# A change to a kernel

A Trainium2 kernel in Tile for eight cores. Each change is traced through the code before it is run; then its result is given, and at the end why.

## The inputs

From the reference program:

~~~python
kernel_name = 'mk_decoder_postln_d1_seqx_r2_18be3a'
~~~

The reference program's inputs, by name, type and shape, before any split over the cores:

~~~text
x: bfloat16 [16, 256, 2048]
ctx_4096: bfloat16 [16, 256, 2048]
L0_ffn_W_base: bfloat16 [2048, 2048]
L0_ffn_gate_W: bfloat16 [8, 2048]
L0_ffn_A: bfloat16 [8, 8, 2048]
L0_ffn_B: bfloat16 [8, 2048, 8]
~~~

## The kernel

This version passes the check below. Lines that stand in the diff are not repeated here, as marked.

~~~python
import contextlib
import ml_dtypes
import numpy as np
from concourse import bass, mybir
from concourse import replica_groups as rg
from concourse.libnrt import PhysicalAddress
BF = mybir.dt.bfloat16
F32 = mybir.dt.float32
U32 = mybir.dt.uint32
ACTF = mybir.ActivationFunctionType
ALU = mybir.AluOpType
AX = mybir.AxisListType
L = 2048
# ... lines 14 to 20 stand in the diff
    return {
        "x": (ax, None, None),
        "ctx_4096": (ax, None, None),
        "L0_ffn_W_base": (ax, None),
        "L0_ffn_B": (None, ax, None),
    }
def dft_tables():
    n1 = np.arange(128)
    d1 = np.zeros((128, 128))
    d1[:, 0] = 1.0
    d1[:, 1] = np.cos(np.pi * n1)
    for k in range(1, 64):
        d1[:, 2 * k] = np.cos(2 * np.pi * k * n1 / 128)
        d1[:, 2 * k + 1] = -np.sin(2 * np.pi * k * n1 / 128)
# ... lines 35 to 42 stand in the diff
            if s == 0:
                ent = [(0, 0), (1024, 0)]
                ent += [(128 * k2, t) for k2 in range(1, 8) for t in (0, 1)]
                ent += [(64 + 128 * k2, t) for k2 in range(8) for t in (0, 1)]
            else:
                ent = [(s + 128 * k2, t) for k2 in range(16) for t in (0, 1)]
            for m, (k, im) in enumerate(ent):
                o = 32 * j + m
                k1 = k % 128
                mult = 1.0 if k in (0, 1024) else 2.0
                real_slot = {0: 0, 64: 1}.get(k1)
                for n2 in range(16):
                    th = 2 * np.pi * k * n2 / L
                    c, sn = np.cos(th), np.sin(th)
                    if real_slot is not None:
                        fwd[g, n2 * 8 + real_slot, o] = -sn if im else c
                        inv[g, o, n2 * 8 + real_slot] = mult * (-sn if im else c) / L
                    else:
                        fwd[g, n2 * 8 + 2 * j, o] = -sn if im else c
                        fwd[g, n2 * 8 + 2 * j + 1, o] = c if im else sn
                        inv[g, o, n2 * 8 + 2 * j] = mult * (-sn if im else c) / L
                        inv[g, o, n2 * 8 + 2 * j + 1] = mult * (c if im else sn) / L
                for bi, b in enumerate(BLAGS):
                    th = 2 * np.pi * k * b / L
                    c, sn = np.cos(th), np.sin(th)
                    cb = 0.5
                    if real_slot is not None:
                        terms = [(real_slot, c, c)]
                    else:
                        terms = [(2 * j, c, c), (2 * j + 1, sn, sn)]
# ... lines 73 to 82 stand in the diff
def route(arm, src, dst):
    base = arm.logical - arm.logical % 8
    ps = rg.logical_to_physical_core_id(base + src, arm.node_id_4)
    pd = rg.logical_to_physical_core_id(base + dst, arm.node_id_4)
    return PhysicalAddress.from_phys(pd, node_id=arm.node_id_4), rg.get_dma_mask_from_physical(ps, pd)
def kernel(tc, ins, outs):
    nc = tc.nc
    groups = [list(range(8))]
    x = ins["x"][:].flatten_outer_dims()
    ctx = ins["ctx_4096"][:].flatten_outer_dims()
    wb, gate, la, lb = (ins[k] for k in ("L0_ffn_W_base", "L0_ffn_gate_W", "L0_ffn_A", "L0_ffn_B"))
    outv = outs[0][:].flatten_outer_dims().rearrange("(r t p) d -> r t p d", r=8, t=4)
    land = nc.dram_tensor("land", [3, 8, 128, L], BF)
    wland = nc.dram_tensor("wland", [8, 2, 128, L], BF)
    bland = nc.dram_tensor("bland", [8, 128, 256], BF)
    wdram = nc.dram_tensor("wdram", [2, 128, L], BF)
# ... lines 99 to 115 stand in the diff
        cpool = pool(name="const", bufs=1)
        k4 = pool(name="k4", bufs=6)
        small = pool(name="small", bufs=4)
# ... lines 119 to 130 stand in the diff
        ident, d1, i1, fwd, zw, gw8, gw0, inv = consts
        xr = [cpool.tile([128, L], BF, name=f"xr{t}") for t in range(4)]
        def ld(eng, out, in_):
            eng.dma_start(out=out, in_=in_)
        cload = lambda eng, i: ld(eng, consts[i][:], tab_dram[i][:])
        ld(nc.sync, xr[0][:], x[0:128, :])
        cload(nc.scalar, 0)
        ld(nc.scalar, xr[1][:], x[128:256, :])
        cload(nc.sync, 1)
        cload(nc.sync, 3)
        bn = cpool.tile([128, 2, 8, 8], BF, name="bn")
        wn = [t4("wn0"), t4("wn1")]
        ld(nc.scalar, wn[0][:], wb[0:128, :])
        ld(nc.sync, wn[1][:], wb[128:256, :])
        for ot in range(2):
            ld(nc.scalar, bn[:, ot], lb[:, ot * 128:(ot + 1) * 128, :].rearrange("e o r -> o e r"))
        ld(nc.scalar, xr[2][:], x[256:384, :])
        cload(nc.sync, 4)
        ld(nc.sync, xr[3][:], x[384:512, :])
        for i in (2, 5, 6, 7):
            cload(nc.sync, i)
        eps_t = cpool.tile([128, 1], F32, name="eps_t")
        nc.vector.memset(eps_t[:], EPS)
        iota8 = cpool.tile([128, 8], F32, name="iota8")
        nc.gpsimd.iota(iota8[:], pattern=[[1, 8]], base=0, channel_multiplier=0, allow_small_or_imprecise_dtypes=True)
        warm = sm("warm", 2)
        nc.scalar.activation(warm[:, 0:1], eps_t[:], ACTF.Ln)
        nc.scalar.activation(warm[:, 1:2], eps_t[:], ACTF.Exp)
        def transposes(which, src_of, n, dst_of, rows=128):
            for i0 in range(0, n, 8):
                m = min(8, n - i0)
                ps = bank(which, BF)
# ... lines 163 to 180 stand in the diff
            for ot in range(2):
                wt = t4("wt")
                wv = wt[:].rearrange("p (k o) -> p k o", k=16)
                yield from transposes(ppm, lambda k: wn[ot][:, k * 128:(k + 1) * 128], 16, lambda a, b: wv[:, a:b, :])
# ... lines 185 to 192 stand in the diff
                    wland[:].rearrange("r t p f -> r (t p) f"), wdram[:].rearrange("t p f -> (t p) f"),
                    remote_sem=cc.sems[0], repeat="R p f -> S R p f")
# ... lines 195 to 202 stand in the diff
            yield from transposes(ppm, lambda k: ga[:72, k * 128:(k + 1) * 128], 16, lambda a, b: gaT[:, a:b, :], rows=72)
        def square_sum(st, c, src):
            junk = small.tile([128, 512], BF, name="junk", tag="junk", bufs=2)
            out = junk[:]
            if len(src.shape) == 3:
                out = out.rearrange("p (n m) -> p n m", m=src.shape[2])
            charge("a", 512 * 0.833 + 160)
            nc.scalar.activation(out, src, ACTF.Square, accum_out=st[:, 1, c:c + 1])
        def ln_stats(st):
            r = sm("lnr", 8)
            nc.vector.reduce_sum(r[:, 0:2], st[:], axis=AX.X)
            nc.vector.tensor_scalar(r[:, 2:4], r[:, 0:2], 1.0 / L, None, ALU.mult)
            nc.vector.scalar_tensor_tensor(r[:, 4:5], r[:, 2:3], r[:, 2:3], r[:, 3:4], ALU.mult, ALU.subtract)
            nc.vector.tensor_scalar(r[:, 5:6], r[:, 4:5], -1.0, 0.0, ALU.mult, ALU.max)
            nc.scalar.activation(r[:, 6:7], r[:, 5:6], ACTF.Ln, bias=eps_t[:])
            nc.scalar.activation(r[:, 7:8], r[:, 6:7], ACTF.Exp, scale=-0.5)
            charge("v", 500)
            charge("a", 200)
            return r
# ... lines 222 to 390 stand in the diff
            for i in range(2):
                cn = t4("cn")
                r0 = b * 256 + i * 128
                ld(nc.sync, cn[:], ctx[r0:r0 + 128, :])
                yield from transposes(ppm, lambda k: cn[:, k * 128:(k + 1) * 128], 16, lambda a, c: cT[:, a:c, i * 128:(i + 1) * 128])
        def attn_stream(b):
            x1 = xr[2 * b:2 * b + 2]
# ... lines 398 to 423 stand in the diff
                for h in range(4):
                    ps = bank(ppm)
# ... lines 426 to 437 stand in the diff
            x2T = cpool.tile([128, L], BF, name="x2T", tag="x2T", bufs=2)
            tv = x2T[:].rearrange("p (i r) -> p i r", i=16)
            yield from transposes(ppm, lambda k: x2[:, k * 128:(k + 1) * 128], 16, lambda a, c: tv[:, a:c, :])
# ... lines 441 to 449 stand in the diff
            nc.vector.max_index(ix[:], m8[:], ls[:, 64:72])
            nc.vector.tensor_copy(fx[:, 0:2], ix[:, 0:2])
            nc.vector.tensor_scalar(fx[:, 2:3], m8[:, 1:2], m8[:, 0:1], None, ALU.subtract)
            nc.scalar.activation(fx[:, 3:4], fx[:, 2:3], ACTF.Exp)
            nc.vector.tensor_scalar(fx[:, 4:5], fx[:, 3:4], 0.5, 0.5, ALU.mult, ALU.add)
            nc.vector.reciprocal(fx[:, 5:6], fx[:, 4:5])
            nc.vector.tensor_tensor(fx[:, 6:7], fx[:, 5:6], fx[:, 3:4], ALU.mult)
            nc.vector.tensor_scalar(wd[:, 0:8], iota8[:], fx[:, 0:1], fx[:, 5:6], ALU.is_equal, ALU.mult)
            nc.vector.tensor_scalar(wd[:, 8:16], iota8[:], fx[:, 1:2], fx[:, 6:7], ALU.is_equal, ALU.mult)
            nc.vector.tensor_tensor(wd[:, 0:8], wd[:, 0:8], wd[:, 8:16], ALU.add)
            hw = small.tile([128, 128], BF, name="hw", tag="hw", bufs=2)
            nc.vector.memset(hw[:, 64:128], 0.0)
            nc.vector.tensor_tensor(
                hw[:, 0:64].rearrange("p (e r) -> p e r", e=8),
                ls[:, 0:64].rearrange("p (e r) -> p e r", e=8),
# ... lines 465 to 471 stand in the diff
        def ffn_cols(t, hs):
            x2 = xr[t]
            x2T, hw, hT, st = ffn_state[t]
# ... lines 475 to 493 stand in the diff
            n = L // pieces
# ... lines 495 to 501 stand in the diff
                for arm in tc.SwitchCoreId([mybir.EngineType.Pool], n=128):
                    rank = arm.logical % 8
                    if rank == 0:
                        if t == 0:
                            cc.wait_entry_barrier(synchronizes=[land[:], land3[:]])
                        tot = sum(route(arm, r, 0)[1].bit_count() for r in range(1, 8))
                    else:
                        pa, mask = route(arm, rank, 0)
                        to = dict(pid=pa.pnc, routing_id=pa.rid, dma_engine_mask=mask)
                    if t < 3:
                        if rank == 0:
                            cc.wait_inc(cc.sems[t], tot, acquire=[land[t]])
                            nc.gpsimd.dma_start(out=outv[1:8, t], in_=land[t, 1:8])
                        else:
                            cc.remote_dma(land[t, rank], xr[t][:], remote_sem=cc.sems[t], **to)
                        continue
                    for p in range(pieces):
                        sl = slice(p * n, (p + 1) * n)
                        sem = cc.sems[3 + p]
                        if rank == 0:
                            cc.wait_inc(sem, tot, acquire=[land3[:, :, sl]])
# ... lines 523 to 563 stand in the diff
~~~

## The check

Each version is built for the chip and then run in the instruction-level simulator with its race detector on. The run must end, and the outputs must be finite and agree with the reference within bounds. A version can fail by a data race, a semaphore race, a deadlock, NaN or inf, wrong values, a read of memory that it has not written, or a refusal by the build. The simulator fills memory that was never written with NaN and refuses most reads of bytes that still belong to an earlier tile. Tile gives a tile its slot at its first write; tiles of one tag take their slots in the order in which the code first writes them, while other ready work may be reordered; a deadlock over slots is found when the kernel is built.

## Change 1, to the kernel above

~~~diff
--- before.py
+++ after.py
@@ -14,7 +14,8 @@
 EPS = 1e-5
 LN2 = 0.6931471805599453
 NPS = 5
-SKEW = 30000
+NST = 3
+W_AT = 65000.0
 BLAGS = [0, 8, 1, 2, 3, 4, 5, 6, 7]
 def input_shard_spec():
     ax = ("core_a", "core_b", "hbm")
@@ -35,8 +36,8 @@
     fwd = np.zeros((16, 128, 128))
     inv = np.zeros((16, 128, 128))
     zw = np.zeros((16, 128, 72))
-    gw8 = np.zeros((16, 128, 128))
-    gw0 = np.zeros((16, 128, 128))
+    gw8 = np.zeros((8, 128, 128))
+    gw0 = np.zeros((8, 128, 128))
     for g in range(16):
         for j in range(4):
             s = 4 * g + j
@@ -73,10 +74,10 @@
                     for q, zv, gv in terms:
                         if bi == 0:
                             zw[g, o, 64 + q] = mult * zv / L
-                            gw0[g, 8 * g + q, o] = cb * gv
+                            gw0[g % 8, 8 * g + q, o] = cb * gv
                         else:
                             zw[g, o, (bi - 1) * 8 + q] = mult * zv / L
-                            gw8[g, 64 * (g % 2) + (bi - 1) * 8 + q, o] = cb * gv
+                            gw8[g // 2, 64 * (g % 2) + (bi - 1) * 8 + q, o] = cb * gv
     part = lambda t: np.ascontiguousarray(t.transpose(1, 0, 2)).reshape(128, -1)
     tabs = [np.eye(128), d1, d1.T.copy(), part(fwd), part(zw), part(gw8), part(gw0), part(inv)]
     return [np.ascontiguousarray(t).astype(ml_dtypes.bfloat16) for t in tabs]
@@ -99,17 +100,65 @@
     bdram = nc.dram_tensor("bdram", [128, 256], BF)
     tabs = dft_tables()
     tab_dram = [nc.inline_tensor(t, name=f"tab{i}") for i, t in enumerate(tabs)]
-    load = {"a": 0.0, "v": 0.0}
+    clock = {"pe": 0.0, "a": 0.0, "v": 0.0}
+    ring = {}
+    done = set()
+    class Stream:
+        def __init__(self, gen, ready=0.0):
+            self.gen, self.ready, self.now, self.end, self.need, self.eng = gen, ready, ready, ready, None, "pe"
+            self.ring, self.open, self.bank = None, [], 0.0
+    cur = [None]
+    def pe(ns):
+        s = cur[0]
+        clock["pe"] = max(clock["pe"], s.ready, s.bank) + ns
+        s.bank = 0.0
+        s.now = clock["pe"] + 180
+        s.end = max(s.end, s.now)
     def charge(who, ns):
-        load[who] += ns
+        s = cur[0]
+        clock[who] = max(clock[who], s.now) + ns
+        s.end = max(s.end, clock[who] + 100)
+    def chain(who, ns):
+        charge(who, ns)
+        cur[0].now = clock[who] + 60
     def cp(out, in_, n, bf=False):
         ca, cv = n * 0.833 + 60, n * (0.521 if bf else 1.042) + 65
-        if load["a"] + ca <= load["v"] + cv:
+        now = cur[0].now
+        if max(clock["a"], now) + ca <= max(clock["v"], now) + cv:
             charge("a", ca)
             nc.scalar.activation(out, in_, ACTF.Copy)
         else:
             charge("v", cv)
             nc.vector.tensor_copy(out, in_)
+    def run(streams):
+        live = list(streams)
+        def start(s):
+            t = max(clock[s.eng], s.ready)
+            if s.ring and s.eng == "pe" and not s.open:
+                t = max(t, ring[s.ring][0][0])
+            return t
+        while live:
+            able = [s for s in live if s.need is None or s.need in done]
+            t0 = min(start(s) for s in able)
+            s = next(s for s in able if start(s) <= t0 + 150)
+            cur[0] = s
+            s.need, s.eng = None, "pe"
+            try:
+                r = next(s.gen)
+            except StopIteration:
+                live.remove(s)
+                r = "B"
+            if r != "hold":
+                for rec in s.open:
+                    rec[0] = s.end
+                s.open = []
+            if r in ("B", "a", "v"):
+                s.ready = s.end
+                if r != "B":
+                    s.eng = r
+            elif isinstance(r, tuple):
+                s.need = r[0]
+                s.ready = max(s.end, r[1] if len(r) > 1 else 0.0)
     stack = contextlib.ExitStack()
     with stack:
         pool = lambda **kw: stack.enter_context(tc.tile_pool(**kw))
@@ -119,12 +168,17 @@
         pps = pool(name="pps", bufs=NPS, space=bass.MemoryType.PSUM)
         ppm = pool(name="ppm", bufs=8 - NPS, space=bass.MemoryType.PSUM)
         early = contextlib.ExitStack()
-        k8 = early.enter_context(tc.tile_pool(name="k8", bufs=1))
-        mid = early.enter_context(tc.tile_pool(name="mid", bufs=2))
+        fpool = early.enter_context(tc.tile_pool(name="fft", bufs=1))
+        ring.update({id(pps): [[0.0] for i in range(NPS)], id(ppm): [[0.0] for i in range(8 - NPS)]})
         def t4(name):
             return k4.tile([128, L], BF, name=name, tag="r4")
-        def bank(which, dtype=F32):
-            return which.tile([128, 512 if dtype == F32 else 1024], dtype, name="bk", tag="bk")
+        def bank(which, dtype=F32, name="bk"):
+            s, r = cur[0], ring[id(which)]
+            s.ring = id(which)
+            s.bank = max(s.bank, r.pop(0)[0])
+            r.append([1e12])
+            s.open.append(r[-1])
+            return which.tile([128, 512 if dtype == F32 else 1024], dtype, name=name, tag="bk")
         def sm(name, n, dtype=F32):
             return small.tile([128, n], dtype, name=name, tag=name)
         consts = [cpool.tile([128, t.shape[1]], BF, name=f"c{i}") for i, t in enumerate(tabs)]
@@ -163,18 +217,15 @@
                 v = ps[:, :m * 128].rearrange("p (i r) -> p i r", i=m)[:, :, :rows]
                 for i in range(m):
                     nc.tensor.transpose(v[:, i, :], src_of(i0 + i), ident[:rows, :rows])
+                pe(66 * m)
                 cp(dst_of(i0, i0 + m), v, m * rows, bf=True)
-                yield 66 * m
-        wfull = [cpool.tile([128, 17, 512], BF, name=f"wfull{j}") for j in range(3)]
+                yield "B" if i0 + 8 >= n else None
+        wfull = [cpool.tile([128, 4, 16, 128], BF, name=f"wfull{j}") for j in range(3 if NST == 3 else 4)]
+        bfull = cpool.tile([128, 8, 256], BF, name="bfull")
         gaT = cpool.tile([128, 16, 72], BF, name="gaT")
         def w_load(j, tile):
             for h in range(2):
-                r = 2 * j + h
-                sl = slice(256 * h, 256 * h + 256)
-                for ot in range(2):
-                    o = 256 * h + 128 * ot
-                    ld(nc.sync, tile[:, 0:16, o:o + 128], wland[r, ot].rearrange("p (k o) -> p k o", k=16))
-                ld(nc.sync, tile[:, 16, sl], bland[r])
+                ld(nc.gpsimd, tile[:, 2 * h:2 * h + 2].rearrange("p t k o -> p t (k o)"), wland[2 * j + h].rearrange("t p f -> p t f"))
         def w_stream():
             bmine = cpool.tile([128, 256], BF, name="bmine")
             nc.gpsimd.memset(bmine[64:128, :], 0.0)
@@ -185,8 +236,9 @@
                 ld(nc.sync, wdram[ot], wt[:])
                 ps = bank(ppm, BF)
                 nc.tensor.transpose(ps[:64, 0:128], bn[:, ot].rearrange("o e r -> o (e r)"), ident[:])
+                pe(66)
                 cp(bmine[0:64, ot * 128:(ot + 1) * 128], ps[:64, 0:128], 128, bf=True)
-                yield 66
+                yield
             ld(nc.sync, bdram[:], bmine[:])
             with tc.collective(replica_groups=groups, shared_outs=[wland[:], bland[:]], sems=2) as cc:
                 iw = cc.remote_dma_broadcast_einops(
@@ -195,8 +247,11 @@
                 ib = cc.remote_dma_broadcast_einops(bland[:], bdram[:], remote_sem=cc.sems[1], repeat="R p f -> S R p f")
                 cc.wait_inc(cc.sems[0], iw, acquire=[wland[:]])
                 cc.wait_inc(cc.sems[1], ib, acquire=[bland[:]])
-            for j in range(3):
+            ld(nc.gpsimd, bfull[:], bland[:].rearrange("r p o -> p r o"))
+            for j in range(len(wfull)):
                 w_load(j, wfull[j])
+            yield
+        def ga_stream():
             ga = t4("ga")
             ld(nc.sync, ga[:64, :], la[:, :, :].rearrange("e r d -> (e r) d"))
             ld(nc.sync, ga[64:72, :], gate[:, :])
@@ -222,169 +277,164 @@
         def normalize(r, ap, n=L):
             nc.vector.tensor_scalar(ap, ap, r[:, 2:3], r[:, 7:8], ALU.subtract, ALU.mult)
             charge("v", n * 0.26 + 65)
-        def fft_stream(b):
-            F = k8.tile([128, 16, 256], BF, name="F", tag=f"F{b}")
-            S2 = k8.tile([128, 16, 256], BF, name="S2", tag="S")
-            VT = k8.tile([128, 9, 256], BF, name="VT", tag="V")
-            two = range(2)
-            rows = [slice(i * 128, (i + 1) * 128) for i in two]
-            xT = [t4("xT") for i in two]
-            for i in two:
-                xv = xr[2 * b + i][:].rearrange("p (n m) -> p m n", m=16)
-                tv = xT[i][:].rearrange("p (i r) -> p i r", i=16)
-                yield from transposes(pps, lambda k: xv[:, k, :], 16, lambda a, c: tv[:, a:c, :])
-            S1 = [None] * 2
-            for i in two:
-                S1[i] = t4("S1")
-                sv = S1[i][:].rearrange("p (g n q) -> p n g q", g=16, n=16)
-                for h in range(4):
-                    ps = bank(pps)
-                    for k in range(4):
-                        n2 = 4 * h + k
-                        nc.tensor.matmul(ps[:, k * 128:(k + 1) * 128], xT[i][:, n2 * 128:(n2 + 1) * 128], d1[:], start=True, stop=True)
-                    cp(sv[:, 4 * h:4 * h + 4], ps[:].rearrange("p (n g q) -> p n g q", n=4, g=16), 512)
-                    yield 300
-            for i in two:
-                yield from transposes(pps, lambda g: S1[i][:, g * 128:(g + 1) * 128], 16, lambda a, c: S2[:, a:c, rows[i]])
+        def fft_stream(t):
+            k = t % NST
+            xt = xr[t]
+            wide = lambda name, dtype=BF: fpool.tile([128, 2304 if dtype == BF else 1152], dtype, name=name, tag=f"w{k}", bufs=2)
+            nine = lambda name: fpool.tile([128, 9, 128], BF, name=name, tag=f"m{k}", bufs=3)
+            F = fpool.tile([128, 16, 128], BF, name="F", tag=f"F{k}")
+            xT = wide("xT")
+            xv = xt[:].rearrange("p (n m) -> p m n", m=16)
+            tv = xT[:, 0:L].rearrange("p (i r) -> p i r", i=16)
+            yield from transposes(pps, lambda j: xv[:, j, :], 16, lambda a, c: tv[:, a:c, :])
+            S1 = wide("S1")
+            sv = S1[:, 0:L].rearrange("p (g n q) -> p n g q", g=16, n=16)
+            for h in range(4):
+                ps = bank(pps)
+                for j in range(4):
+                    nc.tensor.matmul(ps[:, j * 128:(j + 1) * 128], tv[:, 4 * h + j, :], d1[:], start=True, stop=True)
+                pe(264)
+                cp(sv[:, 4 * h:4 * h + 4], ps[:].rearrange("p (n g q) -> p n g q", n=4, g=16), 512)
+                yield "B" if h == 3 else None
+            S2w = wide("S2")
+            S2 = S2w[:, 0:L].rearrange("p (g r) -> p g r", g=16)
+            yield from transposes(pps, lambda g: S1[:, g * 128:(g + 1) * 128], 16, lambda a, c: S2[:, a:c, :])
             sq = S2
-            for h in range(8):
+            for h in range(4):
                 ps = bank(pps)
-                for k in range(2):
-                    g = 2 * h + k
-                    nc.tensor.matmul(ps[:, k * 256:(k + 1) * 256], fwd[:, g * 128:(g + 1) * 128], S2[:, g, :], start=True, stop=True)
-                gs = slice(2 * h, 2 * h + 2)
-                cp(F[:, gs, :], ps[:].rearrange("p (g r) -> p g r", g=2), 512)
-                if load["a"] + 490 < load["v"] + 335:
+                pv = ps[:].rearrange("p (g r) -> p g r", g=4)
+                for j in range(4):
+                    g = 4 * h + j
+                    nc.tensor.matmul(pv[:, j, :], fwd[:, g * 128:(g + 1) * 128], S2[:, g, :], start=True, stop=True)
+                pe(264)
+                gs = slice(4 * h, 4 * h + 4)
+                cp(F[:, gs, :], pv, 512)
+                now = cur[0].now
+                if max(clock["a"], now) + 490 < max(clock["v"], now) + 335:
                     charge("a", 490)
-                    nc.scalar.activation(sq[:, gs, :], ps[:].rearrange("p (g r) -> p g r", g=2), ACTF.Square)
+                    nc.scalar.activation(sq[:, gs, :], pv, ACTF.Square)
                 else:
                     charge("v", 335)
                     nc.vector.tensor_tensor(sq[:, gs, :], F[:, gs, :], F[:, gs, :], ALU.mult)
-                yield 500
-            C = [None] * 2
-            ZT = [None] * 2
-            Zr = [None] * 2
-            for i in two:
-                Zr[i] = mid.tile([128, 9, 128], BF, name="Zr", tag="m2a")
-                zb = bank(pps)
-                for h in range(2):
-                    za = bank(pps)
-                    for k in range(8):
-                        g = 8 * h + k
-                        lhs = sq[:, g, rows[i]]
-                        nc.tensor.matmul(za[:, k * 64:(k + 1) * 64], lhs, zw[:, g * 72:g * 72 + 64], start=True, stop=True)
-                        nc.tensor.matmul(zb[:, g * 8:(g + 1) * 8], lhs, zw[:, g * 72 + 64:g * 72 + 72], start=True, stop=True)
-                    cp(Zr[i][:, 1:9, h * 64:(h + 1) * 64].rearrange("p b (g q) -> p g b q", g=8), za[:].rearrange("p (g b q) -> p g b q", g=8, b=8), 512)
-                    yield 500
-                cp(Zr[i][:, 0, :], zb[:, :128], 128)
-                yield 100
-            for i in two:
-                ZT[i] = mid.tile([128, 9, 128], BF, name="ZT", tag="m2b")
-                yield from transposes(pps, lambda j: Zr[i][:, j, :], 9, lambda a, c: ZT[i][:, a:c, :])
-            rs = [None] * 2
-            T1 = [None] * 2
-            for i in two:
-                C = mid.tile([128, 9, 128], F32, name="C", tag="C", bufs=1)
-                Cf = C[:].rearrange("p b a -> p (b a)")
-                for j0 in range(0, 9, 3):
-                    ps = bank(pps)
-                    for j in range(3):
-                        nc.tensor.matmul(ps[:, j * 128:(j + 1) * 128], ZT[i][:, j0 + j, :], i1[:], start=True, stop=True)
-                    cp(Cf[:, j0 * 128:(j0 + 3) * 128], ps[:, 0:384], 384)
-                    yield 250
-                A, B = Cf[:, 0:256], Cf[:, 256:1152]
-                m8, v = sm("m8", 24), sm("v8", 8)
-                nc.vector.max(m8[:, 8:16], B)
-                nc.vector.max(m8[:, 0:8], A)
-                nc.vector.tensor_copy(m8[:, 16:24], m8[:, 8:16])
-                nc.vector.max(v[:], m8[:])
-                nv = sm("nv", 2)
-                nc.vector.tensor_scalar(nv[:, 0:1], v[:, 0:1], -1.0, None, ALU.mult)
-                nc.vector.tensor_scalar(nv[:, 1:2], v[:, 0:1], -1.0, LN2, ALU.mult, ALU.add)
-                E = mid.tile([128, 1152], BF, name="E", tag="E", bufs=1)
-                nc.scalar.activation(E[:, 256:1152], B, ACTF.Exp, bias=nv[:, 1:2])
-                nc.scalar.activation(E[:, 0:256], A, ACTF.Exp, bias=nv[:, 0:1])
-                charge("a", 1152 * 0.833 + 200)
-                T1[i] = mid.tile([128, 9, 128], BF, name="T1", tag="T1")
-                T2 = mid.tile([128, 9, 128], BF, name="T2", tag="T2", bufs=1)
-                zs = sm("zs", 2)
-                for c, (T, vi, op) in enumerate(((T1[i], 6, ALU.is_ge), (T2, 7, ALU.is_gt))):
-                    nc.vector.scalar_tensor_tensor(T[:].rearrange("p b a -> p (b a)"), Cf, v[:, vi:vi + 1], E[:], op, ALU.mult, accum_out=zs[:, c:c + 1])
-                r = rs[i] = sm("rz", 4)
-                W = T1[i]
-                nc.vector.tensor_tensor(W[:], T1[i][:], T2[:], ALU.add)
-                nc.vector.tensor_scalar(r[:, 0:1], zs[:, 0:1], zs[:, 1:2], 0.5, ALU.add, ALU.mult)
-                nc.vector.reciprocal(r[:, 1:2], r[:, 0:1])
-                nc.vector.scalar_tensor_tensor(r[:, 2:3], W[:, 0, 0:1], 0.5, r[:, 1:2], ALU.mult, ALU.mult)
-                nc.vector.tensor_scalar(r[:, 2:3], r[:, 2:3], 1.0, None, ALU.add)
-                nc.vector.memset(W[:, 0, 0:1], 0.0)
-                charge("v", 6300)
-                xs = xr[2 * b + i]
-                nc.vector.tensor_scalar(xs[:], xs[:], r[:, 2:3], None, ALU.mult)
+                yield "B" if h == 3 else None
+            Zr = nine("Zr")
+            zb = bank(pps)
+            for h in range(2):
+                za = bank(pps)
+                for j in range(8):
+                    g = 8 * h + j
+                    nc.tensor.matmul(za[:, j * 64:(j + 1) * 64], sq[:, g, :], zw[:, g * 72:g * 72 + 64], start=True, stop=True)
+                    nc.tensor.matmul(zb[:, g * 8:(g + 1) * 8], sq[:, g, :], zw[:, g * 72 + 64:g * 72 + 72], start=True, stop=True)
+                pe(500)
+                cp(Zr[:, 1:9, h * 64:(h + 1) * 64].rearrange("p b (g q) -> p g b q", g=8), za[:].rearrange("p (g b q) -> p g b q", g=8, b=8), 512)
+                if h == 1:
+                    cp(Zr[:, 0, :], zb[:, :128], 128)
+                yield "hold" if h == 0 else "B"
+            ZT = nine("ZT")
+            yield from transposes(pps, lambda j: Zr[:, j, :], 9, lambda a, c: ZT[:, a:c, :])
+            C = wide("C", F32)
+            for j0 in range(0, 9, 3):
+                ps = bank(pps)
+                for j in range(3):
+                    nc.tensor.matmul(ps[:, j * 128:(j + 1) * 128], ZT[:, j0 + j, :], i1[:], start=True, stop=True)
+                pe(198)
+                cp(C[:, j0 * 128:(j0 + 3) * 128], ps[:, 0:384], 384)
+                yield "v" if j0 == 6 else None
+            A, B = C[:, 0:256], C[:, 256:1152]
+            m8, v = sm("m8", 24), sm("v8", 8)
+            nc.vector.max(m8[:, 8:16], B)
+            chain("v", 1000)
+            yield "v"
+            nc.vector.max(m8[:, 0:8], A)
+            nc.vector.tensor_copy(m8[:, 16:24], m8[:, 8:16])
+            nc.vector.max(v[:], m8[:])
+            nv = sm("nv", 2)
+            nc.vector.tensor_scalar(nv[:, 0:1], v[:, 0:1], -1.0, None, ALU.mult)
+            nc.vector.tensor_scalar(nv[:, 1:2], v[:, 0:1], -1.0, LN2, ALU.mult, ALU.add)
+            chain("v", 1100)
+            E = nine("E")
+            Ef = E[:].rearrange("p b a -> p (b a)")
+            nc.scalar.activation(Ef[:, 256:1152], B, ACTF.Exp, bias=nv[:, 1:2])
+            nc.scalar.activation(Ef[:, 0:256], A, ACTF.Exp, bias=nv[:, 0:1])
+            chain("a", 1152 * 0.833 + 200)
+            yield "v"
+            zs = sm("zs", 2)
+            T1, T2 = nine("T1"), nine("T2")
+            for c, (T, vi, op) in enumerate(((T1, 6, ALU.is_ge), (T2, 7, ALU.is_gt))):
+                nc.vector.scalar_tensor_tensor(T[:].rearrange("p b a -> p (b a)"), C[:], v[:, vi:vi + 1], Ef, op, ALU.mult, accum_out=zs[:, c:c + 1])
+                chain("v", 1300)
+                yield "v"
+            r = sm("rz", 4)
+            W = T1
+            nc.vector.tensor_tensor(W[:], T1[:], T2[:], ALU.add)
+            nc.vector.tensor_scalar(r[:, 0:1], zs[:, 0:1], zs[:, 1:2], 0.5, ALU.add, ALU.mult)
+            nc.vector.reciprocal(r[:, 1:2], r[:, 0:1])
+            nc.vector.scalar_tensor_tensor(r[:, 2:3], W[:, 0, 0:1], 0.5, r[:, 1:2], ALU.mult, ALU.mult)
+            nc.vector.memset(W[:, 0, 0:1], 0.0)
+            nc.vector.tensor_scalar(r[:, 2:3], r[:, 2:3], 1.0, None, ALU.add)
+            chain("v", 1400)
+            yield "B"
+            nc.vector.tensor_scalar(xt[:], xt[:], r[:, 2:3], None, ALU.mult)
+            charge("v", 600)
+            wT = nine("wT")
+            yield from transposes(pps, lambda j: W[:, j, :], 9, lambda a, c: wT[:, a:c, :])
+            Vr = nine("Vr")
+            vv = Vr[:, 1:9, :].rearrange("p h (g b q) -> p b (h g) q", g=2, b=8)
+            for j0 in (1, 5, 0):
+                ps = bank(pps)
+                for j in range(4 if j0 else 1):
+                    nc.tensor.matmul(ps[:, j * 128:(j + 1) * 128], wT[:, j0 + j, :], d1[:], start=True, stop=True)
+                if j0:
+                    pe(264)
+                    cp(vv[:, j0 - 1:j0 + 3], ps[:].rearrange("p (b g q) -> p b g q", b=4, g=16), 512)
+                else:
+                    pe(66)
+                    cp(Vr[:, 0, :], ps[:, 0:128], 128)
+                yield None if j0 else "B"
+            VT = nine("VT")
+            yield from transposes(pps, lambda j: Vr[:, j, :], 9, lambda a, c: VT[:, a:c, :])
+            Y = F
+            for h in range(4):
+                ps = bank(pps)
+                pv = ps[:].rearrange("p (g r) -> p g r", g=4)
+                for j in range(4):
+                    g = 4 * h + j
+                    p8, c8 = 64 * (g % 2), (g // 2) * 128
+                    p0, c0 = 64 * (g // 8), (g % 8) * 128
+                    nc.tensor.matmul(pv[:, j, :], gw8[p8:p8 + 64, c8:c8 + 128], VT[p8:p8 + 64, 1 + g // 2, :], start=True, stop=False)
+                    nc.tensor.matmul(pv[:, j, :], gw0[p0:p0 + 64, c0:c0 + 128], VT[p0:p0 + 64, 0, :], start=False, stop=True)
+                pe(528)
+                gs = slice(4 * h, 4 * h + 4)
+                nc.vector.tensor_tensor(Y[:, gs, :], F[:, gs, :], pv, ALU.mult)
                 charge("v", 600)
-                yield 1500
-            wT = [None] * 2
-            for i in two:
-                wT[i] = mid.tile([128, 9, 128], BF, name="wT", tag="m2b")
-                yield from transposes(pps, lambda j: T1[i][:, j, :], 9, lambda a, c: wT[i][:, a:c, :])
-            Vr = [None] * 2
-            for i in two:
-                Vr[i] = mid.tile([128, 9, 128], BF, name="Vr", tag="m2a")
-                vv = Vr[i][:, 1:9, :].rearrange("p h (g b q) -> p b (h g) q", g=2, b=8)
-                for j0 in (1, 5, 0):
-                    ps = bank(pps)
-                    for j in range(4 if j0 else 1):
-                        nc.tensor.matmul(ps[:, j * 128:(j + 1) * 128], wT[i][:, j0 + j, :], d1[:], start=True, stop=True)
-                    if j0:
-                        cp(vv[:, j0 - 1:j0 + 3], ps[:].rearrange("p (b g q) -> p b g q", b=4, g=16), 512)
-                    else:
-                        cp(Vr[i][:, 0, :], ps[:, 0:128], 128)
-                    yield 250
-            for i in two:
-                yield from transposes(pps, lambda j: Vr[i][:, j, :], 9, lambda a, c: VT[:, a:c, rows[i]])
-            Y = F
-            for h in range(8):
+                yield "B" if h == 3 else None
+            U = wide("U")
+            uv = U[:, 0:L].rearrange("p (n g q) -> p g n q", g=16, n=16)
+            for h in range(4):
                 ps = bank(pps)
-                for k in range(2):
-                    g = 2 * h + k
-                    o = ps[:, k * 256:(k + 1) * 256]
-                    nc.tensor.matmul(o, gw8[:, g * 128:(g + 1) * 128], VT[:, 1 + g // 2, :], start=True, stop=False)
-                    nc.tensor.matmul(o, gw0[:, g * 128:(g + 1) * 128], VT[:, 0, :], start=False, stop=True)
-                gs = slice(2 * h, 2 * h + 2)
-                nc.vector.tensor_tensor(Y[:, gs, :], F[:, gs, :], ps[:].rearrange("p (g r) -> p g r", g=2), ALU.mult)
-                charge("v", 600)
-                yield 600
-            U = [None] * 2
-            for i in two:
-                U[i] = t4("U")
-                uv = U[i][:].rearrange("p (n g q) -> p g n q", g=16, n=16)
-                for h in range(4):
-                    ps = bank(pps)
-                    for k in range(4):
-                        g = 4 * h + k
-                        nc.tensor.matmul(ps[:, k * 128:(k + 1) * 128], Y[:, g, rows[i]], inv[:, g * 128:(g + 1) * 128], start=True, stop=True)
-                    cp(uv[:, 4 * h:4 * h + 4], ps[:].rearrange("p (g n q) -> p g n q", g=4, n=16), 512)
-                    yield 300
-            UT = [None] * 2
-            for i in two:
-                UT[i] = t4("UT")
-                tv = UT[i][:].rearrange("p (i r) -> p i r", i=16)
-                yield from transposes(pps, lambda k: U[i][:, k * 128:(k + 1) * 128], 16, lambda a, c: tv[:, a:c, :])
-            for i in two:
-                y = xr[2 * b + i]
-                st = small.tile([128, 2, 4], F32, name="st", tag="st")
-                for h in range(4):
-                    ps = bank(pps)
-                    for k in range(4):
-                        n2 = 4 * h + k
-                        nc.tensor.matmul(ps[:, k * 128:(k + 1) * 128], UT[i][:, n2 * 128:(n2 + 1) * 128], i1[:], start=True, stop=True)
-                    yv = y[:].rearrange("p (n m) -> p n m", m=16)[:, :, 4 * h:4 * h + 4]
-                    nc.vector.scalar_tensor_tensor(yv, ps[:].rearrange("p (m n) -> p n m", m=4), rs[i][:, 1:2], yv, ALU.mult, ALU.add, accum_out=st[:, 0, h:h + 1])
-                    charge("v", 670)
-                    square_sum(st, h, yv)
-                    yield 400
-                normalize(ln_stats(st), y[:])
-                yield 200
+                for j in range(4):
+                    g = 4 * h + j
+                    nc.tensor.matmul(ps[:, j * 128:(j + 1) * 128], Y[:, g, :], inv[:, g * 128:(g + 1) * 128], start=True, stop=True)
+                pe(264)
+                cp(uv[:, 4 * h:4 * h + 4], ps[:].rearrange("p (g n q) -> p g n q", g=4, n=16), 512)
+                yield "B" if h == 3 else None
+            UT = wide("UT")
+            tv = UT[:, 0:L].rearrange("p (i r) -> p i r", i=16)
+            yield from transposes(pps, lambda j: U[:, j * 128:(j + 1) * 128], 16, lambda a, c: tv[:, a:c, :])
+            st = small.tile([128, 2, 4], F32, name="st", tag="st")
+            for h in range(4):
+                ps = bank(pps)
+                for j in range(4):
+                    nc.tensor.matmul(ps[:, j * 128:(j + 1) * 128], tv[:, 4 * h + j, :], i1[:], start=True, stop=True)
+                pe(264)
+                yv = xt[:].rearrange("p (n m) -> p n m", m=16)[:, :, 4 * h:4 * h + 4]
+                nc.vector.scalar_tensor_tensor(yv, ps[:].rearrange("p (m n) -> p n m", m=4), r[:, 1:2], yv, ALU.mult, ALU.add, accum_out=st[:, 0, h:h + 1])
+                chain("v", 670)
+                square_sum(st, h, yv)
+                yield "v" if h == 3 else None
+            normalize(ln_stats(st), xt[:])
+            yield "B"
+            done.add(f"fft{t}")
         cTs = {}
         def ctx_stream(b):
             cT = cTs[b] = cpool.tile([128, 16, 256], BF, name="cT", tag="cT")
@@ -398,26 +448,31 @@
             cx = cpool.tile([128, 2, L], BF, name="cx", tag="cx")
             ld(nc.sync, cx[:], ctx[b * 256:(b + 1) * 256, :].rearrange("(i p) s -> p i s", p=128))
             cT = cTs[b]
-            P, x1T = [], []
+            P = []
             for i in range(2):
-                t = t4("x1T")
-                tv = t[:].rearrange("p (i r) -> p i r", i=16)
+                yield (f"fft{2 * b + i}",)
+                x1T = t4("x1T")
+                tv = x1T[:].rearrange("p (i r) -> p i r", i=16)
                 yield from transposes(ppm, lambda k: x1[i][:, k * 128:(k + 1) * 128], 16, lambda a, c: tv[:, a:c, :])
-                x1T.append(t)
-            for i in range(2):
                 ps = bank(ppm)
                 for k in range(16):
-                    nc.tensor.matmul(ps[:, 0:256], x1T[i][:, k * 128:(k + 1) * 128], cT[:, k, :], start=(k == 0), stop=(k == 15))
+                    nc.tensor.matmul(ps[:, 0:256], x1T[:, k * 128:(k + 1) * 128], cT[:, k, :], start=(k == 0), stop=(k == 15))
+                pe(2100)
                 mx = sm("mx", 4)
                 nc.vector.reduce_max(mx[:, 0:1], ps[:, 0:256], axis=AX.X)
                 nc.vector.tensor_scalar(mx[:, 1:2], mx[:, 0:1], -0.0625, None, ALU.mult)
+                chain("v", 530)
                 Pe = small.tile([128, 256], F32, name="Pe", tag="Pe", bufs=2)
                 nc.scalar.activation(Pe[:], ps[:, 0:256], ACTF.Exp, bias=mx[:, 1:2], scale=0.0625, accum_out=mx[:, 2:3])
+                chain("a", 420)
+                yield "v"
                 nc.vector.reciprocal(mx[:, 3:4], mx[:, 2:3])
                 Pb = small.tile([128, 256], BF, name="Pb", tag="Pb", bufs=2)
                 nc.vector.tensor_scalar(Pb[:], Pe[:], mx[:, 3:4], None, ALU.mult)
+                chain("v", 400)
                 P.append(Pb)
-                yield 2200
+                yield "B"
+            done.add(f"sim{b}")
             for i in range(2):
                 z = x1[i]
                 st = small.tile([128, 2, 4], F32, name="st", tag="st")
@@ -426,12 +481,14 @@
                     sl = slice(h * 512, (h + 1) * 512)
                     for j in range(2):
                         nc.tensor.matmul(ps[:], P[j][:, i * 128:(i + 1) * 128], cx[:, j, sl], start=(j == 0), stop=(j == 1))
+                    pe(520)
                     nc.vector.scalar_tensor_tensor(z[:, sl], ps[:], 1.0, z[:, sl], ALU.mult, ALU.add, accum_out=st[:, 0, h:h + 1])
-                    charge("v", 670)
+                    chain("v", 670)
                     square_sum(st, h, z[:, sl])
-                    yield 530
+                    yield "v" if h == 3 else None
                 normalize(ln_stats(st), z[:])
-                yield 200
+                yield
+                done.add(f"attn{2 * b + i}")
         ffn_state = {}
         def ffn_gate(t):
             x2 = xr[t]
@@ -441,9 +498,11 @@
             lg = bank(ppm)
             for k in range(16):
                 nc.tensor.matmul(lg[:, 0:72], x2T[:, k * 128:(k + 1) * 128], gaT[:, k, :], start=(k == 0), stop=(k == 15))
+            pe(600)
             ls = sm("ls", 72)
             nc.vector.tensor_copy(ls[:], lg[:, 0:72])
-            yield 600
+            chain("v", 150)
+            yield "v"
             m8, fx, wd = sm("g8", 8), sm("gf", 8), sm("wd", 16)
             ix = sm("gi", 8, U32)
             nc.vector.max(m8[:], ls[:, 64:72])
@@ -465,7 +524,7 @@
                 wd[:, 0:8].rearrange("p (e o) -> p e o", o=1).to_broadcast([128, 8, 8]),
                 ALU.mult,
             )
-            charge("v", 1200)
+            chain("v", 2200)
             hT = small.tile([128, 128], BF, name="hT", tag="hT", bufs=2)
             st = small.tile([128, 2, 4], F32, name="fst", tag="fst", bufs=2)
             ffn_state[t] = (x2T, hw, hT, st)
@@ -475,19 +534,22 @@
             for h in hs:
                 ps = bank(ppm)
                 for k in range(16):
-                    nc.tensor.matmul(ps[:], x2T[:, k * 128:(k + 1) * 128], wfull[h][:, k, :], start=(k == 0), stop=False)
-                    if k % 4 == 3:
-                        yield 1100
+                    nc.tensor.matmul(ps[:], x2T[:, k * 128:(k + 1) * 128], wfull[h][:, :, k, :], start=(k == 0), stop=False)
+                    if k % 2:
+                        pe(520)
+                        yield "hold"
                 if h == 0:
                     pt = bank(ppm, BF)
                     nc.tensor.transpose(pt[:, 0:128], hw[:], ident[:])
+                    pe(66)
                     cp(hT[:], pt[:, 0:128], 128, bf=True)
-                nc.tensor.matmul(ps[:], hT[:], wfull[h][:, 16, :], start=False, stop=True)
+                nc.tensor.matmul(ps[:], hT[:], bfull[:, 2 * h:2 * h + 2, :], start=False, stop=True)
+                pe(260)
                 sl = slice(h * 512, (h + 1) * 512)
                 nc.vector.scalar_tensor_tensor(x2[:, sl], ps[:], 1.0, x2[:, sl], ALU.mult, ALU.add, accum_out=st[:, 0, h:h + 1])
-                charge("v", 670)
+                chain("v", 670)
                 square_sum(st, h, x2[:, sl])
-                yield 200
+                yield
         def ffn_out(t, pieces=1):
             x2 = xr[t]
             r = ln_stats(ffn_state[t][3])
@@ -495,7 +557,7 @@
             for p in range(pieces):
                 normalize(r, x2[:, p * n:(p + 1) * n], n)
                 ld(nc.sync, outv[0, t, :, p * n:(p + 1) * n], x2[:, p * n:(p + 1) * n])
-            yield 200
+            yield
         def gather_all(cc, land3, pieces):
             n = L // pieces
             for t in range(4):
@@ -523,41 +585,41 @@
                             nc.gpsimd.dma_start(out=outv[1:8, 3, :, sl].rearrange("r p d -> p r d"), in_=land3[:, :, sl])
                         else:
                             cc.remote_dma(land3[:, rank - 1, sl], xr[3][:, sl], remote_sem=sem, **to)
-        def run(streams):
-            live = [[off, k, g] for k, (g, off) in enumerate(streams)]
-            while live:
-                e = min(live)
-                try:
-                    e[0] += next(e[2])
-                except StopIteration:
-                    live.remove(e)
-        def s_a():
-            yield from fft_stream(0)
-            yield from attn_stream(0)
-            yield from ctx_stream(1)
-            for t in range(2):
+        def s_fft(t):
+            if t >= NST:
+                yield (f"fft{t - NST}",)
+            yield from fft_stream(t)
+        def s_attn(b):
+            if b:
+                yield ("sim0",)
+            yield from ctx_stream(b)
+            yield (f"fft{2 * b}",)
+            yield from attn_stream(b)
+        def s_ffn(ts, hs):
+            for t in ts:
+                yield (f"attn{t}", W_AT)
                 yield from ffn_gate(t)
-                yield from ffn_cols(t, range(3))
-        def s_b():
-            yield from fft_stream(1)
-            yield from attn_stream(1)
-        def s_c():
-            yield from w_stream()
-            yield from ctx_stream(0)
-        run([(s_a(), 0), (s_b(), SKEW), (s_c(), 8000)])
+                yield from ffn_cols(t, hs)
+                if 3 in hs:
+                    yield from ffn_out(t)
+        run([Stream(s_fft(0), 3500.0), Stream(s_attn(0), 20000.0), Stream(s_fft(1), 6000.0),
+             Stream(w_stream(), 9000.0), Stream(s_fft(2), 10000.0), Stream(s_fft(3), 10000.0),
+             Stream(s_attn(1), 20000.0), Stream(ga_stream(), 20000.0), Stream(s_ffn((0, 1), range(len(wfull))), 20000.0)])
         early.close()
         lpool = pool(name="late", bufs=1, reuse_waits="tile")
-        wfull.append(lpool.tile([128, 17, 512], BF, name="wfull3"))
-        w_load(3, wfull[3])
+        if NST == 3:
+            wfull.append(lpool.tile([128, 4, 16, 128], BF, name="wfull3"))
+            w_load(3, wfull[3])
         land3 = lpool.tile([128, 7, L], BF, name="land3")
-        def s_d():
-            for t in range(2):
-                yield from ffn_cols(t, [3])
-                yield from ffn_out(t)
+        def s_end():
+            if NST == 3:
+                for t in range(2):
+                    yield from ffn_cols(t, [3])
+                    yield from ffn_out(t)
             for t in range(2, 4):
                 yield from ffn_gate(t)
                 yield from ffn_cols(t, range(4))
                 yield from ffn_out(t, 4 if t == 3 else 1)
-        run([(s_d(), 0)])
+        run([Stream(s_end())])
         with tc.collective(replica_groups=groups, shared_outs=[land[:], land3[:]], sems=7) as cc:
             gather_all(cc, land3, 4)
~~~

### Trace

1. The hunks, in order.
   - Constants: `SKEW` goes; `NST = 3` and `W_AT` come in.
   - Tables: `gw8` and `gw0` shrink from 16 to 8 column blocks, indexed `g // 2` and `g % 8`.
   - A clock model and a new `run` choose the trace order. `bank` keeps a model ring.
   - Pools: `k8` and `mid` become `fft`, with tags `F{k}`, `w{k}` (bufs 2) and `m{k}` (bufs 3).
   - Weights: `wfull` becomes `[128, 4, 16, 128]`, a new `bfull` is added, and the loads move to the gpsimd queue. `ga_stream` is split off.
   - `fft_stream` handles one row tile `t`. The Y stage contracts over 64 partitions.
   - Attention and FFN get new yields; FFN reads `wfull[h][:, :, k, :]` and `bfull[:, 2 * h:2 * h + 2, :]`.
   - The final streams are reorganised and the late pool holds the new `wfull3`.

2. Table packing. For g=0, the `gw8` rows are 0..63 of block 0; for g=1, rows 64..127 of block 0; for g=15, rows 64..127 of block 7. The reader uses `p8, c8 = 64 * (g % 2), (g // 2) * 128`, which gives the same places. `gw0` writes row `8 * g + q` of block `g % 8`: g=0 is in rows 0..7, g=7 in 56..63, g=8 in 64..71 of block 0, g=15 in 120..127 of block 7. The reader uses `64 * (g // 8), (g % 8) * 128`. Within a 64-row half, one block holds only one g, so nothing foreign is summed. `VT[p8:p8 + 64, 1 + g // 2, :]` and `VT[p0:p0 + 64, 0, :]` start on the same partitions as their weights. The values are right.

3. Does `run` end? The needs are `fft0` for stream 3, `sim0` for attention 1, `fft2` and `fft3`, and `attn0`, `attn1` for FFN. Each is added by a generator that does not wait on its consumer, so `able` is never empty. `ring` is popped and appended once per bank, so its length stays 5 or 3. A modelled 1e12 only affects trace order and the choice between ScalarE and VectorE.

4. Space, per partition. Tables: 256·3 + 4096 + 2304 + 2048 + 2048 + 4096 = 15360. `xr` 16384, `wfull` 49152, `bfull` 4096, `gaT` 2304, `cT` 8192, `cx` 8192, two `x2T` 8192, and `bn`, `bmine`, `iota8`, `eps_t` about 804. That is about 112676. `k4` is 24576. The printed `small` tags come to about 8992. `fft` is 3·(2·4608 + 3·2304 + 4096) = 60672. The sum is about 206916 against about 212,800, leaving about 6 KB. Rounding the small tiles up costs a few hundred bytes. The late pool needs 16384 + 28672 = 45056, inside the 60672 released. PSUM is 5 + 3 banks.

5. Slots in `fft`. `w{k}` goes xT, S1, S2, C, U, UT with two slots: S2 needs xT released after the `d1` matmuls, C needs S1 released, U needs S2, UT needs C. Each predecessor's last reader is earlier in the same stream. `m{k}` goes Zr, ZT, E, T1, T2, wT, Vr, VT with three slots: at T1, Zr has been transposed; at T2, ZT has been multiplied; wT takes E's slot; Vr takes T2's after the add; VT takes T1's after the wT transposes. Stream 3 shares k=0 with stream 0 but waits for `fft0`. No cycle here.

6. Can held PSUM slots deadlock? Three streams can each hold `zb`, three of five slots. Two slots still circulate through `za` and the other tiles, whose readers need no later PSUM tile. In `ppm`, FFN holds `ps` and takes `pt` at h=0; the third slot serves attention and the transposes, each freed by its reader. Attention 1's `Pb` may wait for attention 0's two `Pb`, but its score bank is already freed by the `Exp` into `Pe`, so attention 0's matmuls proceed. `cx` of batch 1 waits for batch 0's readers, which do not need that load. This closes.

7. FFN layout. `wland[r, ot]` is laid out `p (k o)`, and the load puts r=2j+h into `tile[:, 2 * h:2 * h + 2]`. For h=0 and k=0 the operand is four runs of 128 columns, 512 in total, in order (r, ot, o), which is the old column order. `bfull[:, 2 * h:2 * h + 2, :]` is 512 columns, from `bland` arranged `r p o -> p r o`. Both DMAs follow `wait_inc` with `acquire` on the DRAM tensors. Every byte read is written under these names.

8. In-place data. `sq = S2` is overwritten per group of four after that group's `fwd` matmuls. `Y = F` multiplies each group onto itself. `xt` is scaled after its transposes have read it. These are tracked tile accesses. The two-scan `max` chain and `W[:, 0, 0:1]` keep their order: r[:, 2:3] reads before the memset.

9. The Y stage on TensorE. Before the change both matmuls used all 128 rows:
   `nc.tensor.matmul(o, gw8[:, ...], VT[:, 1 + g // 2, :], ...)`.
   Now they are
   `gw8[p8:p8 + 64, c8:c8 + 128], VT[p8:p8 + 64, ...], start=True, stop=False` and
   `gw0[p0:p0 + 64, c0:c0 + 128], VT[p0:p0 + 64, 0, :], start=False, stop=True`,
   both into `pv[:, j, :]`, one 2 KiB bank per h.
   First trips, h=0: g=0 uses rows 0 and 0; g=1 uses rows 64 then 0; g=2 uses 0, 0; g=3 uses 64, 0. Middle, h=2: g=8 uses 0 then 64; g=9 uses 64, 64; g=10 uses 0, 64. Last, h=3: g=15 uses 64, 64, after g=14 with 0, 64. Every bank therefore takes consecutive writes from row tile 0 and row tile 64, on all 128 output partitions.

10. Does anything order those writes? The TensorE page of the Trainium skill says that operands starting on different row groups run concurrently, with starts a few nanoseconds apart, since weight loads for another row group are pulled ahead. Completion in program order does not stop their writes overlapping. The Trainium skill's PSUM page says that different row tiles may not access one bank at the same time, that software must synchronise them, and that two such TensorE writes raise `PSUM_COLLISION`. Tile gives two TensorE instructions queue order only, and states row tiles in one bank as the exception to its protection. No semaphore or other-engine step stands between the g=1 pair: the next non-TensorE access is the `tensor_tensor` after all eight matmuls. Could one bank per row tile save it? No: `ps = bank(pps)` is taken once per h, and the pair accumulates into the same addresses.

11. Other partial contractions. The `ga` transposes use 72 rows, always from partition 0, so they form one row tile. The `bn` transpose uses all 128. The Zr, C, U and Vr stages contract over 128. Only the Y stage mixes row tiles.

12. Weighing. Space, slots, table contents and weight layout close. The Y stage is met in the first FFT stream at h=0, g=1, and on every schedule the row-64 and row-0 matmuls are unordered writers of one bank. The forecast is a PSUM bank conflict between TensorE writes. The remaining doubt is whether the race detector models row tiles that closely.

Verdict before the run: it fails with a data race (chance of passing: 21 in 100).

### Result

The version failed with a data race.

~~~text
concourse.bass_interp.WorkerRaceCondition: Worker process crashed during simulation: 1 (exit code 1), 2 (exit code 1), 3 (exit code 1), 4 (exit code 1), 5 (exit code 1), 6 (exit code 1), 7 (exit code 1), 8 (exit code 1)
Worker 1 raised bass_rust.PsumBankConflict: PSUM bank conflict (core 0): PE WRITE(bk_866) and the earlier PE WRITE(bk_866) both use PSUM bank 2, partitions 0-31, and nothing orders them: the earlier instruction is PE instruction #906 and engine PE is only synchronized with PE instructions through #900. PSUM collision: two Tensor Engine matmuls from different row tiles (stationary operands at SBUF partitions 0 and 64, tiling mode 64x128) write the same PSUM bank quadrant (partitions 0-127 and 0-127) without ordering. The PE array runs different row tiles of one tiling mode concurrently; on trn2 [cut]
Prior Instruction I-868 :  PE Matmult out=[dt.float32@bk_866_set:[[512, 128], [1, 128]]] in=[dt.bfloat16@VT_852_set:[[1152, 64], [1, 128]], dt.bfloat16@c6_118_set:[[1024, 64], [1, 128]]] start_tensor_calc=False stop_tensor_calc=True tile_size=(64, 128) tile_position=(0, 0) ldweights=False  layer=timed_kernel
Current Instruction I-869 :  PE Matmult out=[dt.float32@bk_866_set+128:[[512, 128], [1, 128]]] in=[dt.bfloat16@VT_852_set+73856:[[1152, 64], [1, 128]], dt.bfloat16@c5_117_set+65536:[[1024, 64], [1, 128]]] start_tensor_calc=True stop_tensor_calc=False tile_size=(64, 128) tile_position=(64, 0) ldweights=False  layer=timed_kernel
Prior Instruction Traceback:
File "kernel.py", line 605, in kernel
run([Stream(s_fft(0), 3500.0), Stream(s_attn(0), 20000.0), Stream(s_fft(1), 6000.0),
File "kernel.py", line 147, in run
r = next(s.gen)
File "kernel.py", line 591, in s_fft
yield from fft_stream(t)
~~~

## Trying a fix

Step 9 found this. I-868 is g=0's `gw0` matmul (c6, rows 0), and I-869 is g=1's `gw8` matmul (c5 + 65536, rows 64), both into `bk_866`. A repair must give every bank one row tile, for `gw0` and `gw8` alike. The message is cut after "on trn2".

~~~diff
--- before.py
+++ after.py
@@ -75,5 +75,5 @@
                         if bi == 0:
                             zw[g, o, 64 + q] = mult * zv / L
-                            gw0[g % 8, 8 * g + q, o] = cb * gv
+                            gw0[g // 2, 64 * (g % 2) + 8 * (g // 2) + q, o] = cb * gv
                         else:
                             zw[g, o, (bi - 1) * 8 + q] = mult * zv / L
@@ -390,21 +390,22 @@
                 else:
                     pe(66)
-                    cp(Vr[:, 0, :], ps[:, 0:128], 128)
+                    cp(Vr[:, 0, :].rearrange("p (b a q) -> p a b q", b=2, q=8), ps[:, 0:128].rearrange("p (a b q) -> p a b q", b=2, q=8), 128)
                 yield None if j0 else "B"
             VT = nine("VT")
             yield from transposes(pps, lambda j: Vr[:, j, :], 9, lambda a, c: VT[:, a:c, :])
             Y = F
+            Yv = Y[:].rearrange("p (j b) r -> p b j r", b=2)
             for h in range(4):
                 ps = bank(pps)
                 pv = ps[:].rearrange("p (g r) -> p g r", g=4)
+                b0, j0 = h % 2, 4 * (h // 2)
+                p8 = 64 * b0
                 for j in range(4):
-                    g = 4 * h + j
-                    p8, c8 = 64 * (g % 2), (g // 2) * 128
-                    p0, c0 = 64 * (g // 8), (g % 8) * 128
-                    nc.tensor.matmul(pv[:, j, :], gw8[p8:p8 + 64, c8:c8 + 128], VT[p8:p8 + 64, 1 + g // 2, :], start=True, stop=False)
-                    nc.tensor.matmul(pv[:, j, :], gw0[p0:p0 + 64, c0:c0 + 128], VT[p0:p0 + 64, 0, :], start=False, stop=True)
+                    c8 = (j0 + j) * 128
+                    nc.tensor.matmul(pv[:, j, :], gw8[p8:p8 + 64, c8:c8 + 128], VT[p8:p8 + 64, 1 + j0 + j, :], start=True, stop=False)
+                    nc.tensor.matmul(pv[:, j, :], gw0[p8:p8 + 64, c8:c8 + 128], VT[p8:p8 + 64, 0, :], start=False, stop=True)
                 pe(528)
-                gs = slice(4 * h, 4 * h + 4)
-                nc.vector.tensor_tensor(Y[:, gs, :], F[:, gs, :], pv, ALU.mult)
+                yg = Yv[:, b0, j0:j0 + 4, :]
+                nc.vector.tensor_tensor(yg, yg, pv, ALU.mult)
                 charge("v", 600)
                 yield "B" if h == 3 else None
~~~

Each bank now takes four g of one parity. Lag 0 of an even g lies in rows 0 to 63 and of an odd g in rows 64 to 127, matching its table block, so all eight matmuls share one row tile. Space, table widths and bank counts stay. The risks are a slip in the permuted copy or the strided view of `F`, and a later fault hidden so far in the rewritten streams, loads or slots. Chance of passing: 77 in 100.

The patched version passed the check.

The run confirms that the race is gone and that values stay within bounds; the patched version was not run on a chip. The patch cures the fault and keeps the halved tables and the 64-row contraction, but U's first group now needs two Y banks instead of one. "must give every bank one row tile" is too strong: an enforced wait between the tiles would also order them. The hunks were tested only together.

## Why change 1 failed

The deciding rule is in the message and on the Trainium skill's PSUM page: TensorE writes from different row tiles of one tiling mode may not use one bank × quadrant at once, and software must order them. Before the change both matmuls contracted over all 128 partitions, so only one row tile wrote each bank. On a chip the same fault is to be expected: for two such writes that page reports error 1004 at 4 or more fp32 columns per matmul, and here there are 128.

The trace in hindsight. The forecast was right. Steps 9 and 10 decided it: the row starts traced by hand, then the PSUM rule. Step 10 tests "the g=1 pair", which accumulates at one address; the reported pair begins one matmul earlier and writes different columns. Both pairs mix the tiles, so the conclusion stands. Its question whether one bank per row tile could help is answered for the layout as changed; the patched version moves lag 0 so that both matmuls of a g share a row tile, and then one tile per bank is possible.

Step 3 is false in its list: "The needs are" omits `fft1`, which `attn_stream(0)` yields for i=1, as well as `fft0` for attention 0. Its conclusion survives, since `s_fft(1)` does not depend on attention.

Step 5's "wT takes E's slot" and similar pairings guess the allocator's choice.

The result settles step 12's doubt: the detector does model row tiles.

To carry over. When a matmul contraction is split so that operands start at different partitions, list the row start of every TensorE write to each PSUM bank. If row tiles of one tiling mode mix in one bank and quadrant with nothing ordering them, neither disjoint columns nor queue order protects the writes.
